# A change to a kernel

A Trainium2 kernel in raw Bass. Each change is traced through the code before it is run; then its result is given, and at the end why.

## The inputs

From the reference program:

~~~python
kernel_name = 'mk_macaron_d1_jaxref_r8_393d83'
_drawn_inputs = setup_inputs
def setup_inputs(seed: int=0):
    np.random.seed(seed)
    _w = jnp.asarray
    def _L0_attn_setup():
        import math
        import jax, jax.numpy as jnp
        import numpy as np
        BATCH, LENGTH, D_MODEL, D_STATE = (8, 256, 128, 64)
        DT_MIN, DT_MAX = (0.001, 0.1)
        key = jax.random.key(seed)
        k1, k2, k3, k4 = jax.random.split(key, 4)
        x = jax.random.normal(k1, (BATCH, LENGTH, D_MODEL), dtype=jnp.float32)
        log_dt = jax.random.uniform(k2, (D_MODEL,), dtype=jnp.float32) * (math.log(DT_MAX) - math.log(DT_MIN)) + math.log(DT_MIN)
        scale = 1.0 / math.sqrt(D_STATE)
        B = jax.random.normal(k3, (D_MODEL, D_STATE), dtype=jnp.float32) * scale
        C = jax.random.normal(k4, (D_MODEL, D_STATE), dtype=jnp.float32) * scale
        D = jnp.ones((D_MODEL,), dtype=jnp.float32)
        return {'x': x, 'log_dt': log_dt, 'B': B, 'C': C, 'D': D}
    _L0_attn_in = _L0_attn_setup()
    def _L0_ffn_setup():
        import jax, jax.numpy as jnp
        import numpy as np
        N_EMBD = 128
        N_EXPERTS = 8
        TOP_K = 2
        B, T = (4, 256)
        key = jax.random.key(seed)
        ks = jax.random.split(key, 8)
        C, E, H = (N_EMBD, N_EXPERTS, 4 * N_EMBD)
        s_in = 1.0 / np.sqrt(C)
        s_hid = 1.0 / np.sqrt(H)
        x = jax.random.normal(ks[0], (B, T, C), dtype=jnp.float32)
        W1 = jax.random.uniform(ks[1], (E, C, H), minval=-s_in, maxval=s_in, dtype=jnp.float32)
        b1 = jax.random.uniform(ks[2], (E, H), minval=-s_in, maxval=s_in, dtype=jnp.float32)
        W2 = jax.random.uniform(ks[3], (E, H, C), minval=-s_hid, maxval=s_hid, dtype=jnp.float32)
        b2 = jax.random.uniform(ks[4], (E, C), minval=-s_hid, maxval=s_hid, dtype=jnp.float32)
        Wg = jax.random.uniform(ks[5], (C, E), minval=-s_in, maxval=s_in, dtype=jnp.float32)
        bg = jax.random.uniform(ks[6], (E,), minval=-s_in, maxval=s_in, dtype=jnp.float32)
        return {'x': x, 'W1': W1, 'b1': b1, 'W2': W2, 'b2': b2, 'Wg': Wg, 'bg': bg}
    _L0_ffn_in = _L0_ffn_setup()
    _d = {'L0_attn_x': _L0_attn_in['x'], 'L0_attn_log_dt': _L0_attn_in['log_dt'], 'L0_attn_B': _L0_attn_in['B'], 'L0_attn_C': _L0_attn_in['C'], 'L0_attn_D': _L0_attn_in['D'], 'L0_ffn_W1': _L0_ffn_in['W1'], 'L0_ffn_b1': _L0_ffn_in['b1'], 'L0_ffn_W2': _L0_ffn_in['W2'], 'L0_ffn_b2': _L0_ffn_in['b2'], 'L0_ffn_Wg': _L0_ffn_in['Wg'], 'L0_ffn_bg': _L0_ffn_in['bg']}
    _x0 = _d['L0_attn_x']
    _d['L0_attn_x'] = jax.random.normal(jax.random.fold_in(jax.random.key(seed), 1), (16, 256, 128), dtype=_x0.dtype)
    del _x0
    return _d
def setup_inputs(seed=0):
    import zlib
    import numpy as np
    out = dict(_drawn_inputs(seed))
    spreads = {'L0_attn_D': (1.0, 0.2)}
    factors = {'L0_attn_log_dt': 64.0,
     'L0_attn_B': 64.0,
     'L0_attn_C': 64.0,
     'L0_ffn_b1': 5.063,
     'L0_ffn_b2': 4.234}
    for name, (base, spread) in spreads.items():
        noise = np.random.default_rng([zlib.crc32(name.encode()), seed]).standard_normal(out[name].shape)
        drawn = base * np.exp(spread * noise) if base else spread * noise
        out[name] = jnp.asarray(drawn.astype(out[name].dtype))
    for name, factor in factors.items():
        out[name] = (out[name] * factor).astype(out[name].dtype)
    return out
~~~

## The kernel

This version passes the check below. Parts that the changes do not touch are left out, as marked.

~~~python
import concourse.bass as bass
from concourse import mybir
from contextlib import ExitStack
P = 128
BATCH, LENGTH, D = 16, 256, 128
N_STATE = 64
E, HID, TOP_K = 8, 512, 2
HC = HID // P
NT = BATCH * LENGTH // P
G = 2
TG = NT // G
# ... lines 12 to 24 stand in the diff
KPAD = LENGTH + P
CB = 32
TC = 16
T_PARTS = D // TC
T_PLACES = T_PARTS - 1
def toeplitz_place(part, g):
    return part if part not in (0, T_PARTS - 1) else (0 if part else (0 if g == 0 else 2))
def conv_blocks(g):
    return [0, 1, 2, 3] if g == 0 else [1, 2, 3, 0]
def run_rounds(eng, base, blocks, straight=False):
    if straight:
        for r in range(ROUNDS):
            blocks(base + r * ROUND, r, r == 0, r == ROUNDS - 1)
        return
    blocks(base, 0, True, False)
    with eng.Fori(1, ROUNDS - 1) as r:
        blocks(r * ROUND + base, r, False, False)
    blocks(base + (ROUNDS - 1) * ROUND, ROUNDS - 1, False, True)
def block_steps(base, end):
    return [(u, base + u) for u in range(NB - (ROUNDS - 1) * ROUND if end else ROUND)]
NORMS = {("router", 0, 0): TG, ("router", 0, 1): TG, ("conv_a", 1, 1): TG // 2, ("conv_b", 1, 1): TG // 2,
         ("router", 1, 0): TG, ("router", 1, 1): TG}
HALVES = {"conv_a": range(TG // 2), "conv_b": range(TG // 2, TG), "router": range(TG)}
# ... lines 48 to 58 stand in the diff
    F32, F16, BF16, I32, U32 = mybir.dt.float32, mybir.dt.float16, mybir.dt.bfloat16, mybir.dt.int32, mybir.dt.uint32
    ALU, ACT, AX = mybir.AluOpType, mybir.ActivationFunctionType, mybir.AxisListType
    RMAX = bass.bass_isa.ReduceOp.max
    with ExitStack() as ctx:
        def sb(name, shape, dt=F32):
            return ctx.enter_context(nc.sbuf_tensor(name, shape, dt))
        def sem(name):
# ... lines 66 to 77 stand in the diff
        b1rows = sb("b1rows", [P, P], F16)
        b2rows = sb("b2rows", [P, D], BF16)
        sel = sb("sel", [P, E * HC], F16)
        sel3 = sb("sel3", [P, E], F16)
# ... lines 82 to 84 left out
        ident16 = sb("ident16", [P, P], F16)
        before16 = sb("before16", [P, P], F16)
        ones16 = sb("ones16", [P, P], F16)
        back16 = sb("back16", [P, P], F16)
# ... lines 89 to 100 stand in the diff
        xnt = between[:, 1536:1536 + 2 * P].rearrange("p (a c) -> p a c", a=2)
        TE = TG * E
        mv = sb("mv", [P, NT, 2])
# ... lines 104 to 106 left out
        xm = sb("xm", [P, 2, D])
# ... lines 108 to 110 left out
        oh = sb("oh", [P, TOP_K, TE], F16)
        ohk = [oh[:, k, :].rearrange("p (t e) -> p t e", e=E) for k in range(TOP_K)]
        chosen = sb("chosen", [P, TOP_K, TE])
        slotf = sb("slotf", [P, TOP_K, TG])
        ohs = sb("ohs", [P, TG, E], F16)
# ... lines 116 to 122 left out
        cnti = sb("cnti", [P, E], I32)
        ends = sb("ends", [P, E])
        slots = sb("slots", [P, LAYERS * G, TOP_K, TG], I32)
        prob = sb("prob", [P, LAYERS * G, TOP_K, TG])
        et1 = between[0:1, 1024:1024 + NB * E].rearrange("p (j e) -> p j e", e=E)
        et2 = sb("et2", [1, NB])
        etab = sb("etab", [1, LAYERS * G * NB], I32)
        prio = sb("prio", [P, E])
# ... lines 131 to 138 stand in the diff
        def scratch(n):
            used[0] += n
            assert used[0] <= T_PLACES * TC * LENGTH
            return tview[:, used[0] - n:used[0]]
        w1st, w2st = scratch(E * HID), scratch(E * HID)
        w1chunk = lambda k: w1st.rearrange("p (e k q) -> p e k q", e=E, k=HC)[:, :, k, :]
        w2chunk = lambda k: w2st.rearrange("p (e k c) -> p e k c", e=E, k=HC)[:, :, k, :]
        w1part = lambda s, k: w1p[s][k].rearrange("p (e q) -> p e q", e=E)
# ... lines 147 to 153 stand in the diff
        kdiag = scratch(P)
        onesf = scratch(P)
        dcol = scratch(1)
        wparts = scratch(5)
        b1f, b2f = scratch(P), scratch(D)
        bank = [ctx.enter_context(nc.psum_tensor(f"bank{i}", [P, 512], F32)) for i in range(8)]
        HB, XB, YB = bank[0:4], bank[4:6], bank[6:8]
        CVB, CBK = HB, YB
        LG = XB[0]
        s_x = sems("s_x", 4)
        s_w1, s_w2, s_b1, s_b2, s_wg, s_s4 = (sem(n) for n in ("s_w1", "s_w2", "s_b1", "s_b2", "s_wg", "s_s4"))
        s_bzero = sem("s_bzero")
        s_zero = sem("s_zero")
        s_zfill = sem("s_zfill")
# ... lines 168 to 174 left out
        s_wready = sem("s_wready")
        s_kin = sem("s_kin")
# ... lines 177 to 183 stand in the diff
        s_kinv = sem("s_kinv")
        s_kinvc = sem("s_kinvc")
# ... lines 186 to 200 left out
        s_route = sem("s_route")
        s_scat = sems("s_scat", SC_SEMS)
        s_xs = sems("s_xs", XS_RING)
        s_xt = sem("s_xt")
        s_xtc = sem("s_xtc")
        s_h = sem("s_h")
        s_relu = sem("s_relu")
        s_hl = sem("s_hl")
# ... lines 209 to 216 stand in the diff
        s_revc = sem("s_revc")
        s_cv = sem("s_cv")
        s_cve = sem("s_cve")
        s_out = sem("s_out")
# ... lines 221 to 226 stand in the diff
            XQ = NT // 4
            sp.dma_start(xa[:, 0:XQ, :], x_t[:, 0:XQ, :]).then_inc(s_x[0], 16)
            sp.dma_start(xa[:, XQ:2 * XQ, :], x_t[:, XQ:2 * XQ, :]).then_inc(s_x[1], 16)
            sp.dma_start(wgs[:, :], wg).then_inc(s_wg, 16)
            sp.dma_start(bgs[:, :], bg.rearrange("(a e) -> a e", a=1).to_broadcast([P, E])).then_inc(s_wg, 16)
            sp.dma_start(xa[:, 2 * XQ:3 * XQ, :], x_t[:, 2 * XQ:3 * XQ, :]).then_inc(s_x[2], 16)
            sp.dma_start(xa[:, 3 * XQ:, :], x_t[:, 3 * XQ:, :]).then_inc(s_x[3], 16)
            sp.dma_start(w1st.rearrange("p (e h) -> p e h", e=E), w1.rearrange("e c h -> c e h")).then_inc(s_w1, 16)
            sp.dma_start(w2st.rearrange("p (j c) -> p j c", c=D),
                         w2.rearrange("e (k p) c -> p (e k) c", k=HC)).then_inc(s_w2, 16)
            def load_toeplitz(channel, count, place, signal):
# ... lines 238 to 264 stand in the diff
                        if toeplitz and start and u == ROUND - 1:
                            sp.wait_ge(s_kst, 16)
                            sp.wait_ge(s_kinvc, 1)
                        if toeplitz and not start and not end:
# ... lines 269 to 288 stand in the diff
            done = [0]
            def link(ins):
                done[0] += 1
# ... lines 292 to 297 stand in the diff
            nc.gpsimd.affine_select(out=ident[:, :], in_=ident[:, :], compare_op=ALU.not_equal, fill=1.0,
                                    base=0, pattern=[[-1, P]], channel_multiplier=1).then_inc(s_const, 1)
            link(nc.gpsimd.memset(ident16[:, :], 0.0))
            nc.gpsimd.affine_select(out=ident16[:, :], in_=ident16[:, :], compare_op=ALU.not_equal, fill=1.0,
                                    base=0, pattern=[[-1, P]], channel_multiplier=1).then_inc(s_const, 1)
# ... lines 303 to 308 stand in the diff
            link(nc.gpsimd.memset(before16[:, :], 1.0))
            nc.gpsimd.affine_select(out=before16[:, :], in_=before16[:, :], compare_op=ALU.is_gt, fill=0.0,
                                    base=0, pattern=[[1, P]], channel_multiplier=-1).then_inc(s_const, 1)
            link(nc.gpsimd.memset(segm[:, :, :], 1.0))
            nc.gpsimd.memset(segm[:, :, 0:1], 0.0).then_inc(s_const, 1)
            nc.gpsimd.iota(prio[:, :], pattern=[[-1, E]], base=E, channel_multiplier=0,
                           allow_small_or_imprecise_dtypes=True).then_inc(s_const, 1)
            nc.gpsimd.iota(tstart[:, :, :], pattern=[[BR, NB], [0, E]], base=0, channel_multiplier=0,
                           allow_small_or_imprecise_dtypes=True).then_inc(s_const, 1)
            nc.gpsimd.iota(nar, pattern=[[1, N_STATE]], base=1, channel_multiplier=0,
                           allow_small_or_imprecise_dtypes=True).then_inc(s_const, 1)
            nc.gpsimd.iota(kramp, pattern=[[1, LENGTH]], base=0, channel_multiplier=0,
# ... lines 321 to 323 left out
            link(nc.gpsimd.affine_select(out=sel[:, :], in_=sel[:, :], compare_op=ALU.not_equal, fill=1.0,
                                         base=0, pattern=[[-1, E * HC]], channel_multiplier=1))
            nc.gpsimd.affine_select(out=sel[:, :], in_=sel[:, :], compare_op=ALU.not_equal, fill=1.0,
                                    base=-32, pattern=[[-1, E * HC]], channel_multiplier=1).then_inc(s_const, 1)
            link(nc.gpsimd.memset(sel3[:, :], 0.0))
            for row in (0, 32, 64):
                ins = nc.gpsimd.affine_select(out=sel3[:, :], in_=sel3[:, :], compare_op=ALU.not_equal, fill=1.0,
                                              base=-row, pattern=[[-1, E]], channel_multiplier=1)
                if row < 64:
                    link(ins)
# ... lines 334 to 394 stand in the diff
            act.dma_start(sbt, s4_b).then_inc(s_s4, 16)
            act.dma_start(sct, s4_c).then_inc(s_s4, 16)
# ... lines 397 to 404 stand in the diff
            for row in (0, 32, 64):
                act.dma_start(b2f[row:row + E, :], b2).then_inc(s_b2, 16)
            LOWER, UPPER = range(TG // 2), range(TG // 2, TG)
            def normalise(kind, layer, g, tiles=None):
                def copy(m):
# ... lines 410 to 412 left out
                    nc.scalar.activation(xnt[:, m % 2, :], CBK[m % 2][:, 0:P], ACT.Copy).then_inc(s_xntc, 1)
                gate_tile = lg_of(layer, g) * TG
                tiles = HALVES[kind] if tiles is None else tiles
                for i in tiles:
                    n = norm_base(kind, layer, g) + i - HALVES[kind][0]
# ... lines 418 to 420 left out
                    if kind == "router" and i >= XN_RING:
                        act.wait_ge(s_xnt, gate_tile + i - XN_RING + 1)
                    nc.scalar.activation(xn[:, n % XN_RING, :], xa[:, g * TG + i, :], ACT.Identity,
                                         scale=rstd[:, i:i + 1], bias=nmr[:, i:i + 1]).then_inc(s_xn, 1)
                    if kind == "router" and i > tiles[0]:
                        copy(gate_tile + i - 1)
                if kind == "router":
                    copy(gate_tile + tiles[-1])
            def router_exps(layer, g):
                q = lg_of(layer, g)
# ... lines 431 to 433 left out
                nc.scalar.activation(m2[:, :], mt[:, :], ACT.Exp).then_inc(s_rexp, 1)
            def reversed_copies(g):
# ... lines 436 to 443 stand in the diff
                    nc.scalar.activation(w1part(0, k), w1chunk(k), ACT.Copy,
                                         scale=wsc[:, 2:3]).then_inc(s_wh, 1)
                for k in range(HC):
                    nc.scalar.activation(w2part(0, k), w2chunk(k), ACT.Copy,
                                         scale=wsc[:, 3:4]).then_inc(s_wh, 1)
            def kernel_power(n):
                nc.scalar.activation(kexp[:, bass.ds(n, 1), :].rearrange("p a l -> p (a l)"), kramp, ACT.Exp,
                                     scale=loga[:, bass.ds(n, 1)]).then_inc(s_kexp, 1)
            def experts(layer, g, kernel=False):
                base = lg_of(layer, g) * NB
                def copy_xt(n, v):
                    act.wait_ge(s_xt, n + 1)
                    if not first(n, 2):
                        act.wait_ge(s_h, 2 * n - 2)
                    nc.scalar.activation(xt[:, v % 2, :], XB[v % 2][:, 0:BR].bitcast(F16), ACT.Copy).then_inc(s_xtc, 1)
# ... lines 459 to 463 left out
                        nc.scalar.activation(hh[:, v % 2, j * 512:(j + 1) * 512], HB[2 * (v % 2) + j][:, :],
                                             ACT.Relu).then_inc(s_relu, 1)
# ... lines 466 to 472 stand in the diff
                copy_xt(base, base)
                def blocks(n0, r, start, end):
# ... lines 475 to 481 stand in the diff
                        if powers:
                            kernel_powers(u, 0)
                        relu(n0 + u, v)
                        if powers:
                            kernel_powers(u, 1)
                        if not start or u:
                            output(n0 + u - 1, v - 1)
                run_rounds(act, base, blocks)
                output(base + NB - 1, base + NB - 1)
# ... lines 491 to 493 left out
            act.wait_ge(s_kt, 1)
            nc.scalar.activation(th, dta, ACT.Tanh, scale=0.5).then_inc(s_ac, 1)
            router_exps(0, 0)
            normalise("router", 0, 1, LOWER)
# ... lines 498 to 500 left out
            act.wait_ge(s_kt, 2)
            experts(0, 0, kernel=True)
# ... lines 503 to 514 left out
        def _(dve):
            V = nc.vector
            done = [0]
            def link(ins):
                done[0] += 1
                ins.then_inc(s_chain, 1)
                dve.wait_ge(s_chain, done[0])
            def x_loaded(t):
                if t % (NT // 4) == 0:
                    dve.wait_ge(s_x[t // (NT // 4)], 16)
# ... lines 525 to 553 left out
            def split_tiles(kind, layer, g, tiles=None):
                tiles = HALVES[kind] if tiles is None else tiles
# ... lines 556 to 565 left out
            def route(layer, g, beside=()):
# ... lines 567 to 587 left out
                V.tensor_tensor(ohs[:, :, :], ohk[0], ohk[1], ALU.add).then_inc(s_oh, 1)
# ... lines 589 to 591 left out
                before = CBK[0][:, 0:TE].rearrange("p (t e) -> p t e", e=E)
# ... lines 593 to 603 left out
                dve.wait_ge(s_xl, norm_base("router", layer, g) + TG)
# ... lines 605 to 613 left out
                V.tensor_copy(slots[:, q, :, :], slotf[:, :, :]).then_inc(s_route, 1)
# ... lines 615 to 619 left out
            def weight_maxima(i):
                st, half = (w1st, w2st)[i // 2], E * HID // 2
# ... lines 622 to 630 left out
            def bias_rows():
# ... lines 632 to 637 left out
                V.tensor_tensor(wsc[:, 7:8], wsc[:, 2:3], wsc[:, 3:4], ALU.mult).then_inc(s_kin, 1)
# ... lines 639 to 643 left out
                link(V.tensor_scalar(b2f, b2f, wsc[:, 7:8], None, ALU.mult))
                for rows in (96, 64, 32):
                    if rows < 96:
                        link(V.tensor_tensor(b2f[0:rows, :], b2f[0:rows, :], b2rows[0:rows, :], ALU.subtract))
                    link(V.tensor_copy(b2rows[0:rows, :], b2f[0:rows, :]))
            def weights_low(part, chunk, scale, i, ks):
                for k in ks:
                    dve.wait_ge(s_wh, i * HC + k + 1)
                    V.scalar_tensor_tensor(part(1, k), chunk(k), scale, part(0, k),
                                           ALU.mult, ALU.subtract).then_inc(s_wready, 1)
            def kernel_rates():
                dve.wait_ge(s_const, 17)
                dve.wait_ge(s_ac, 1)
                V.tensor_scalar(dta, nar, dtt, -0.5, ALU.mult, ALU.mult).then_inc(s_kt, 1)
                dve.wait_ge(s_kt, 1)
            def kernel_arguments():
# ... lines 660 to 662 left out
                link(V.tensor_scalar(rden, th, -1.0, 1.0, ALU.mult, ALU.add))
                link(V.reciprocal(kw, rden))
                link(V.scalar_tensor_tensor(rden, th, -4.0, kw, ALU.mult, ALU.mult))
                link(V.tensor_tensor(rden, rden, rn, ALU.mult))
                link(V.tensor_tensor(rden, rden, sbt, ALU.mult))
# ... lines 668 to 682 stand in the diff
                link(V.tensor_scalar(kal.bitcast(I32), kmx.bitcast(I32), EXPONENT, EXPONENT, ALU.bitwise_and, ALU.bitwise_xor))
                link(V.tensor_scalar(kiv.bitcast(I32), kmx.bitcast(I32), EXPONENT, None, ALU.bitwise_and))
                link(V.tensor_scalar(kiv, kiv, 0.5, None, ALU.mult))
                V.tensor_scalar(kdiag, ident[:, :], kiv, None, ALU.mult).then_inc(s_kdiag, 1)
                link(V.tensor_scalar(kpad[:, P:, 0], kacc, kal, None, ALU.mult))
                V.scalar_tensor_tensor(kpad[:, P:, 1], kacc, kal, kpad[:, P:, 0], ALU.mult, ALU.subtract).then_inc(s_kpad, 1)
            def experts(layer, g, kernel=False, beside=None):
                base = lg_of(layer, g) * NB
                def split(n, v):
                    for j in range(2):
                        half = slice(j * 512, (j + 1) * 512)
                        dve.wait_ge(s_relu, 2 * n + j + 1)
                        V.scalar_tensor_tensor(hl[:, v % 2, half], HB[2 * (v % 2) + j][:, :], 0.0, hh[:, v % 2, half],
                                               ALU.max, ALU.subtract).then_inc(s_hl, 1)
                def output(n, v):
                    dve.wait_ge(s_ya, n + 1)
                    y = YB[v % 2][:, :].rearrange("p (a s c) -> p a s c", a=2, s=2)
# ... lines 700 to 712 stand in the diff
                output(base + NB - 1, base + NB - 1)
# ... lines 714 to 726 stand in the diff
                    combine(1, 0, [i - 1])
            BATCH_TILES = 4
            def first_conv_input(i):
                if i == 0:
                    dve.wait_ge(s_kinv, 1)
                    V.tensor_copy(kinv[:, :], CBK[1][:, 0:D]).then_inc(s_kinvc, 1)
                if 1 <= i <= TG:
                    combine(0, 0, [i - 1])
                b, step = divmod(i - 1 - BATCH_TILES, BATCH_TILES)
                if 0 <= b < TG // BATCH_TILES:
# ... lines 737 to 742 left out
                    if step >= 2:
# ... lines 744 to 748 left out
                        for i, c in enumerate(two):
                            ins = V.tensor_scalar(xm[:, i, :], xa[:, c, :], rstd[:, c:c + 1], nmr[:, c:c + 1],
# ... lines 751 to 756 left out
            def old_parts_scattered(groups):
                for k in range(SC_SEMS):
                    dve.wait_ge(s_scat[k], 16 * groups * (TG * TOP_K // SC_SEMS))
# ... lines 760 to 762 left out
            def conv_output(g, order):
                for i in order:
                    cb = conv_blocks(g)[i]
                    n = g * (D // CB) + i
                    dve.wait_ge(s_cv, n + 1)
                    tmp = cvt[:, n % 2, :].rearrange("p (t c) -> p t c", c=CB)
                    scale = kinv[:, cb * CB:(cb + 1) * CB].rearrange("p (a c) -> p a c", a=1).to_broadcast([P, TG, CB])
                    V.tensor_tensor(tmp, CVB[n % 4][:, :].rearrange("p (t c) -> p t c", c=CB), scale, ALU.mult).then_inc(s_cve, 1)
                    dve.wait_ge(s_cve, n + 1)
                    dst = xa[:, g * TG:(g + 1) * TG, cb * CB:(cb + 1) * CB]
                    link(V.tensor_tensor(dst, dst, tmp, ALU.add))
            ALL, LOWER, UPPER, BLOCKS = range(TG), range(TG // 2), range(TG // 2, TG), range(D // CB)
            statistics(0, LOWER, x_loaded)
            deviations(0, LOWER)
# ... lines 777 to 786 left out
            split_tiles("router", 0, 1, LOWER)
# ... lines 788 to 794 left out
            scale_prob(0, 2)
            experts(0, 0, kernel=True)
# ... lines 797 to 813 stand in the diff
            split_tiles("router", 1, 0)
            route(1, 0, beside=(lambda: conv_output(1, [0]), lambda: conv_output(1, [1])))
            conv_output(1, [2, 3])
            for cols in (LOWER, UPPER):
# ... lines 818 to 824 left out
            combine(1, 1, ALL)
        @block.tensor
        def _(pe):
            def mm(o, a, b, start, stop):
                return nc.tensor.matmul(o, lhsT=a, rhs=b, start=start, stop=stop)
            def logits(layer, g):
                q = lg_of(layer, g)
                def product(n):
                    t = n - q * TG
                    pe.wait_ge(s_xntc, n + 1)
                    mm(LG[:, t * E:(t + 1) * E], xnt[:, n % 2, :], wgs[:, :], True, True).then_inc(s_gate, 1)
                if q:
                    pe.wait_ge(s_route, q)
                if layer:
                    pe.wait_ge(s_revc, G * (TG // 2))
                for t in range(TG):
# ... lines 841 to 845 left out
                    nc.tensor.transpose(CBK[n % 2][:, 0:P], xn[:, m % XN_RING, :], ident[:, :]).then_inc(s_xnt, 1)
# ... lines 847 to 858 left out
            def experts(layer, g, prepare_output=None):
                base = lg_of(layer, g) * NB
                pe.wait_ge(s_route, (layer + 1) * G)
                def front(n, v):
                    pe.wait_ge(s_xs[v % XS_RING], (n - v % XS_RING) * (16 // XS_RING) + 16)
# ... lines 864 to 870 left out
                    last.then_inc(s_xt, 1)
                def hidden(n, v, e):
                    pe.wait_ge(s_xtc, n + 1)
                    xh, xl = xt[:, v % 2, 0:BR], xt[:, v % 2, BR:2 * BR]
                    for j in range(2):
# ... lines 876 to 878 left out
                        row = sel[:, bass.ds(e * HC + 2 * j, 2)].rearrange("p (k a) -> p k a", a=1).to_broadcast([P, 2, BR])
# ... lines 880 to 887 left out
                def output(n, v, e):
                    pe.wait_ge(s_hl, 2 * n + 2)
                    if not first(n, 2):
                        pe.wait_ge(s_yc, n - 1)
# ... lines 892 to 898 left out
                    row = b2rows[:, :].rearrange("p (a c) -> p a c", a=1).to_broadcast([P, 2, D])
                    mm(b[:, :, 0, :], sel3[:, bass.ds(e, 1)].to_broadcast([P, P]), row, False, True).then_inc(s_y, 1)
# ... lines 901 to 903 left out
                def blocks(n0, r, start, end):
# ... lines 905 to 907 left out
                    pe.load(er[0:len(steps)], etab[0:1, bass.ds(n0, len(steps))])
                    before = None if start else value(ep)
                    for u, v in steps:
                        if not (end and (u, v) == steps[-1]):
                            front(n0 + u + 1, v + 1)
                        e = value(er[u])
                        hidden(n0 + u, v, e)
                        if prepare_output and start and u == 1:
                            prepare_output()
                        if not start or u:
                            output(n0 + u - 1, v - 1, before)
                        before = e
                run_rounds(pe, base, blocks)
                output(base + NB - 1, base + NB - 1, value(er[len(block_steps(base, True)) - 1]))
            def reverse(g):
                pe.wait_ge(s_yc, G * NB)
                for i in range(TG // 2):
# ... lines 925 to 928 left out
                    else:
                        kind = "conv_a" if 2 * i < TG // 2 else "conv_b"
# ... lines 931 to 938 stand in the diff
                    cb = conv_blocks(g)[i]
                    n = g * (D // CB) + i
# ... lines 941 to 943 left out
                    for c in range(CB):
                        d = cb * CB + c
                        part = d // TC
                        if d == 0 and g == 0:
                            pe.wait_ge(s_toep, 16 * (ROUNDS - 2) * ROUND)
                        if d == D - TC and g == 0:
# ... lines 950 to 952 left out
                        at = toeplitz_place(part, g) * TC + d % TC
# ... lines 954 to 956 left out
                        xh, xl = xhl[:, a:z, 0, d], xhl[:, a:z, 1, d]
                        xh0, xl0 = xhl[:, a:z:2, 0, d], xhl[:, a:z:2, 1, d]
                        o, o1 = b[:, :, c], b[:, 1::2, c]
                        mm(o, th0, xh, True, False)
                        mm(o, th0, xl, False, False)
# ... lines 962 to 973 left out
            def kernel_scales():
                pe.wait_ge(s_kdiag, 1)
                pe.wait_ge(s_yc, NB)
                mm(CBK[1][:, 0:D], onesf, kdiag, True, True).then_inc(s_kinv, 1)
# ... lines 978 to 993 left out
def kernel(**inputs):
# ... lines 995 to 1008 left out
~~~

## The check

Each version is built for the chip and then run in the instruction-level simulator with its race detector on. The run must end, and the outputs must be finite and agree with the reference within bounds. A version can fail by a data race, a semaphore race, a deadlock, NaN or inf, wrong values, a read of memory that it has not written, or a refusal by the build. The simulator fills memory that was never written with NaN and refuses most reads of bytes that still belong to an earlier tile. The race detector takes semaphore waits and drains, with what follows from them, as order. Queue order serves between TensorE's matmuls and transposes, except in the row-tile case below; on another engine it does not order a compute instruction's write after an earlier compute instruction's read, whatever the distance. It also counts as data races, when nothing orders them, two engines on one PSUM bank and 32-partition quadrant, reads included; two matmuls from different row tiles of one tiling mode into one bank and quadrant; and two Pool instructions in which different Q7 cores both read or both write the same 16 partitions, the cores being counted from each operand's start partition. A wait on an engine's compute instruction covers its earlier compute instructions. Most reads of SBUF or PSUM bytes last written under another tensor's name are refused, padding included.

## Change 1, to the kernel above

~~~diff
--- before.py
+++ after.py
@@ -12,13 +12,14 @@
 BR = 2 * P
 ROUND = 4
 NB = (TG * P * TOP_K - E) // BR + E
+ROW = 2 * D + 2
+SPARE = NB * BR
 ROUNDS = -(-NB // ROUND)
 STATES_PER_BLOCK = N_STATE // ((ROUNDS - 2) * ROUND)
 LAYERS = 2
 EPS = 1e-5
 LOG_FLOOR = -23.025850929940457
 XS_RING, YS_RING, XN_RING, YG_RING = 4, 2, 4, 4
-KSUM = 8
 TINY = 1e-15
 SC_SEMS = 8
 EXPONENT = 0x7F800000
@@ -48,11 +49,6 @@
 def norm_base(kind, layer, g):
     keys = list(NORMS)
     return sum(NORMS[k] for k in keys[:keys.index((kind, layer, g))])
-def gather_ring(q):
-    return 2 * YG_RING if q % G == G - 1 else YG_RING
-def gather_count(q, t):
-    r = t % gather_ring(q)
-    return t // gather_ring(q) + 1 + sum(TG // gather_ring(p) for p in range(q) if r < gather_ring(p))
 def first(n, count):
     return isinstance(n, int) and n < count
 def macaron_kernel(nc, x, log_dt, s4_b, s4_c, s4_d, w1, b1, w2, b2, wg, bg, out):
@@ -66,12 +62,14 @@
             return ctx.enter_context(nc.semaphore(name))
         def sems(name, n):
             return [sem(f"{name}{i}") for i in range(n)]
-        slot_x = [nc.dram_tensor(f"slot_x{g}", [NB * BR, 2 * D], F16, kind="Internal").ap() for g in range(G)]
-        slot_y = [[nc.dram_tensor(f"slot_y{l}{g}", [NB * BR, D], F32, kind="Internal").ap()
+        slot_x = [nc.dram_tensor(f"slot_x{g}", [NB * BR, ROW], F16, kind="Internal").ap() for g in range(G)]
+        pair_y = [[nc.dram_tensor(f"pair_y{l}{g}", [SPARE + TOP_K * TG * P, D], F32, kind="Internal").ap()
                    for g in range(G)] for l in range(LAYERS)]
         kern_d = nc.dram_tensor("kern_d", [P, 2 * KPAD], F16, kind="Internal").ap()
         xa = sb("xa", [P, NT, D])
-        xhl = sb("xhl", [P, NT, 2, D], F16)
+        xrow = sb("xrow", [P, NT, ROW], F16)
+        xparts = xrow[:, :, 0:2 * D]
+        xhl = xparts.rearrange("p t (s c) -> p t s c", s=2)
         w1p = [[sb(f"w1p{s}{k}", [P, E * P], F16) for k in range(HC)] for s in range(2)]
         w2p = [sb(f"w2p{k}", [P, E * 2 * D], F16) for k in range(HC)]
         toep = sb("toep", [P, T_PLACES * TC, 2 * LENGTH], F16)
@@ -89,12 +87,14 @@
         kinv = sb("kinv", [P, D])
         wsc = sb("wsc", [P, 8])
         wmax = sb("wmax", [P, 2])
-        xs = sb("xs", [P, XS_RING, 2, 2 * D], F16)
+        xs = sb("xs", [P, XS_RING, 2, ROW], F16)
         xt = sb("xt", [P, 2, 2 * BR], F16)
         hsplit = sb("hsplit", [P, 4, HC * BR], F16)
         hh, hl = hsplit[:, 0:2, :], hsplit[:, 2:4, :]
         ysb = sb("ysb", [P, YS_RING, 2, D])
         yg = sb("yg", [P, YG_RING, TOP_K, D])
+        ids = sb("ids", [P, TOP_K, TG], I32)
+        spare = sb("spare", [P, 2 * NB, 1], I32)
         between = hsplit[:, :, :].rearrange("p a b -> p (a b)").bitcast(F32)
         cvt = between[:, 0:1024].rearrange("p (a b) -> p a b", a=2)
         xn = between[:, 1024:1024 + XN_RING * D].rearrange("p (a c) -> p a c", a=XN_RING)
@@ -131,8 +131,6 @@
         segm = sb("segm", [P, E, TG], F16)
         one8 = sb("one8", [P, E])
         tstart = sb("tstart", [1, NB, E], F16)
-        ygs = [yg[:, r, :, :] for r in range(YG_RING)] + \
-              [xs[:, r, :, :].rearrange("p a c -> p (a c)").bitcast(F32).rearrange("p (k c) -> p k c", k=TOP_K) for r in range(XS_RING)]
         zero16 = xt[:, 0, 0:2 * D]
         tview = toep[:, :, :].rearrange("p a b -> p (a b)").bitcast(F32)
         used = [0]
@@ -147,7 +145,7 @@
         w2part = lambda s, k: w2p[k].rearrange("p (e s c) -> p e s c", e=E, s=2)[:, :, s, :]
         kramp = scratch(LENGTH)
         kexp = scratch(N_STATE * LENGTH).rearrange("p (n l) -> p n l", n=N_STATE)
-        kacc, kaccp = scratch(LENGTH), scratch(LENGTH)
+        kacc = scratch(LENGTH)
         kpad = scratch(KPAD).bitcast(F16).rearrange("p (k s) -> p k s", s=2)
         nar, dta, loga, th, rden, rn, kw, sbt, sct = (scratch(N_STATE) for _ in range(9))
         ldt, dtt, kmx, kal, kiv = (scratch(1) for _ in range(5))
@@ -177,7 +175,6 @@
         s_kt = sem("s_kt")
         s_kexp = sem("s_kexp")
         s_kacc = sem("s_kacc")
-        s_kaccp = sem("s_kaccp")
         s_kpad = sem("s_kpad")
         s_kst = sem("s_kst")
         s_kdiag = sem("s_kdiag")
@@ -209,8 +206,8 @@
         s_y = sem("s_y")
         s_ya = sem("s_ya")
         s_yc = sem("s_yc")
-        s_yst = sems("s_yst", YS_RING)
-        s_yg = [sems(f"s_yg{k}", 2 * YG_RING) for k in range(TOP_K)]
+        s_yst = [sems(f"s_yst{a}", YS_RING) for a in range(2)]
+        s_yg = [sems(f"s_yg{g}", YG_RING) for g in range(G)]
         s_part = sem("s_part")
         s_comb = sem("s_comb")
         s_rev = sem("s_rev")
@@ -221,6 +218,17 @@
         x_t = x.rearrange("b (h p) c -> p (b h) c", p=P)
         out_t = out.rearrange("b (h p) c -> p (b h) c", p=P)
         lg_of = lambda layer, g: layer * G + g
+        def outputs_of_tile(eng, layer, g, t):
+            q = lg_of(layer, g)
+            if t == 0:
+                for a in range(2):
+                    for r in range(YS_RING):
+                        eng.wait_ge(s_yst[a][r], 16 * len([n for n in range((q + 1) * NB) if n % YS_RING == r]))
+            n = q * TG + t
+            if n >= YG_RING:
+                eng.wait_ge(s_comb, n - YG_RING + 1)
+            rows = pair_y[layer][g][SPARE:, :].rearrange("(k t p) c -> p t k c", k=TOP_K, p=P)[:, t, :, :]
+            eng.dma_start(yg[:, n % YG_RING, :, :], rows).then_inc(s_yg[g][n % YG_RING], 16)
         block = ctx.enter_context(nc.Block())
         @block.sync
         def _(sp):
@@ -238,27 +246,20 @@
                 src = bass.AP(kern_d.tensor, 2, [[2, P], [2 * KPAD, P], [1, 2 * LENGTH]])
                 sp.dma_start(toep[:, bass.ds(place, count), :], src[:, bass.ds(channel, count), :]).then_inc(signal, 16)
             TD = T_PLACES * TC // ((ROUNDS - 2) * ROUND)
-            STORE_LAG = ROUND
             def expert_io(layer, g, toeplitz=False):
                 base = lg_of(layer, g) * NB
                 for k in range(SC_SEMS):
                     sp.wait_ge(s_scat[k], 16 * (lg_of(layer, g) + 1) * (TG * TOP_K // SC_SEMS))
-                def rows_of(scratch, n, base=base):
-                    return scratch[bass.ds((n - base) * BR, BR), :].rearrange("(a p) c -> p a c", p=P)
                 def load(n, v):
                     if not first(n, XS_RING):
                         sp.wait_ge(s_xt, n - (XS_RING - 1))
-                    sp.dma_start(xs[:, v % XS_RING, :, :], rows_of(slot_x[g], n)).then_inc(s_xs[v % XS_RING], 16)
-                def store(n, v, g=g, base=base):
-                    sp.wait_ge(s_yc, n + 1)
-                    sp.dma_start(rows_of(slot_y[layer][g], n, base), ysb[:, v % YS_RING, :, :]).then_inc(s_yst[v % YS_RING], 16)
+                        for a in range(2):
+                            sp.wait_ge(s_yst[a][v % YS_RING], (n - v % YS_RING) * (16 // YS_RING) - (XS_RING // YS_RING - 1) * 16)
+                    rows = slot_x[g][bass.ds((n - base) * BR, BR), :].rearrange("(a p) c -> p a c", p=P)
+                    sp.dma_start(xs[:, v % XS_RING, :, :], rows).then_inc(s_xs[v % XS_RING], 16)
                 def blocks(n0, r, start, end):
                     for u, v in block_steps(base, end):
                         load(n0 + u, v)
-                        if not start:
-                            store(n0 + u - STORE_LAG, v)
-                        elif g:
-                            store(n0 + u - STORE_LAG, v, g - 1, base - NB)
                         if toeplitz and start and u == 2:
                             sp.wait_ge(s_kpad, 1)
                             sp.dma_start(kern_d, kpad.rearrange("p k s -> p (k s)")).then_inc(s_kst, 16)
@@ -269,20 +270,32 @@
                             c = (r - 1) * (ROUND * TD) + u * TD
                             load_toeplitz(c, TD, c, s_toep)
                 run_rounds(sp, base, blocks)
-                if g == G - 1:
-                    for n in range(base + NB - STORE_LAG, base + NB):
-                        store(n, n)
+            def load_outputs(layer, tiles):
+                for t in tiles:
+                    outputs_of_tile(sp, layer, G - 1, t)
             expert_io(0, 0)
             expert_io(0, 1, toeplitz=True)
+            sp.wait_ge(s_zero, 2)
+            sp.wait_ge(s_xt, G * NB)
+            for g in range(G):
+                sp.dma_start(slot_x[g].rearrange("(t p) c -> p t c", p=P)[:, :, 2 * D:], spare[:, :, :].bitcast(F16)).then_inc(s_zfill, 16)
+            load_outputs(0, range(TG // 2))
             sp.wait_ge(s_cv, 1)
             load_toeplitz(D - TC, TC, 0, s_tlast)
+            load_outputs(0, range(TG // 2, TG))
             sp.wait_ge(s_cv, D // CB + 1)
             load_toeplitz(0, TC, 2 * TC, s_tagain)
             for g in range(G):
                 expert_io(1, g)
-            for t in range(NT):
+            for t in range(TG):
                 sp.wait_ge(s_comb, NT + t + 1)
                 sp.dma_start(out_t[:, t, :], xa[:, t, :]).then_inc(s_out, 16)
+            for t in range(TG + 2):
+                if t < TG:
+                    load_outputs(1, [t])
+                if t >= 2:
+                    sp.wait_ge(s_comb, NT + TG + t - 1)
+                    sp.dma_start(out_t[:, TG + t - 2, :], xa[:, TG + t - 2, :]).then_inc(s_out, 16)
             sp.wait_ge(s_out, 16 * NT)
         @block.gpsimd
         def _(pool):
@@ -292,6 +305,7 @@
                 ins.then_inc(s_id, 1)
                 pool.wait_ge(s_id, done[0])
             nc.gpsimd.memset(zero16, 0.0).then_inc(s_zero, 1)
+            nc.gpsimd.iota(spare[:, :, :], pattern=[[P, 2 * NB], [0, 1]], base=0, channel_multiplier=1).then_inc(s_zero, 1)
             nc.gpsimd.memset(b1f, 0.0).then_inc(s_bzero, 1)
             nc.gpsimd.memset(b2f, 0.0).then_inc(s_bzero, 1)
             link(nc.gpsimd.memset(ident[:, :], 0.0))
@@ -303,6 +317,7 @@
             link(nc.gpsimd.memset(back16[:, :], 0.0))
             nc.gpsimd.affine_select(out=back16[:, :], in_=back16[:, :], compare_op=ALU.not_equal, fill=1.0,
                                     base=1 - P, pattern=[[1, P]], channel_multiplier=1).then_inc(s_const, 1)
+            nc.gpsimd.iota(ids[:, :, :], pattern=[[TG * P, TOP_K], [P, TG]], base=SPARE, channel_multiplier=1).then_inc(s_zero, 1)
             nc.gpsimd.memset(ones16[:, :], 1.0).then_inc(s_const, 1)
             nc.gpsimd.memset(onesf, 1.0).then_inc(s_const, 1)
             nc.gpsimd.memset(one8[:, :], 1.0).then_inc(s_const, 1)
@@ -334,61 +349,50 @@
             ins.then_inc(s_const, 1)
             nc.gpsimd.memset(b1rows[:, :], 0.0).then_inc(s_const, 1)
             nc.gpsimd.memset(b2rows[:, :], 0.0).then_inc(s_const, 1)
-            def scatter(layer, g):
+            HALF = TG // 2
+            def scatter(layer, g, order):
                 q = lg_of(layer, g)
-                pool.wait_ge(s_route, q + 1)
-                for t in range(TG):
-                    if q == 0 and t == 2:
+                for i in order:
+                    k, t = divmod(i, TG)
+                    if i == 0:
+                        pool.wait_ge(s_route, q + 1)
+                        pool.wait_ge(s_zfill, 16 * G * (layer + 2))
+                    if i % HALF == 0:
+                        rows = xrow[:, g * TG + t:g * TG + t + HALF, 2 * D:].bitcast(I32)
+                        link(nc.gpsimd.tensor_copy(rows, ids[:, k, t:t + HALF].rearrange("p (t a) -> p t a", a=1)))
+                    if q == 0 and i == 4:
                         pool.wait_ge(s_wmax, 1)
                         nc.gpsimd.partition_all_reduce(wmax[:, :], wsc[:, 0:2], P, RMAX).then_inc(s_wall, 1)
-                    for k in range(TOP_K):
-                        i = t * TOP_K + k
-                        uses = q * (TG * TOP_K // SC_SEMS) + i // SC_SEMS
-                        if uses:
-                            pool.wait_ge(s_scat[i % SC_SEMS], 16 * uses)
-                        pool.indirect_dma_start(
-                            out=slot_x[g],
-                            out_offset=bass.IndirectOffsetOnAxis(ap=slots[:, q, k, t:t + 1].bitcast(U32), axis=0),
-                            in_=xhl[:, g * TG + t, :, :].rearrange("p s c -> p (s c)"), in_offset=None).then_inc(s_scat[i % SC_SEMS], 16)
-            def kernel_sum():
-                pool.wait_ge(s_kt, 2)
-                acc = kexp[:, N_STATE // 2:N_STATE // 2 + KSUM, :]
-                for n in range(N_STATE // 2, N_STATE, KSUM):
-                    pool.wait_ge(s_kexp, 2 * (n - N_STATE // 2 + KSUM))
-                    states = kexp[:, n:n + KSUM, :]
-                    weights = kw[:, n:n + KSUM].rearrange("p (n a) -> p n a", a=1).to_broadcast([P, KSUM, LENGTH])
-                    link(nc.gpsimd.tensor_tensor(states, states, weights, ALU.mult))
-                    if n > N_STATE // 2:
-                        link(nc.gpsimd.tensor_tensor(acc, acc, states, ALU.add))
-                half = KSUM // 2
-                while half > 1:
-                    link(nc.gpsimd.tensor_tensor(acc[:, 0:half, :], acc[:, 0:half, :], acc[:, half:2 * half, :], ALU.add))
-                    half //= 2
-                nc.gpsimd.tensor_tensor(kaccp, acc[:, 0, :], acc[:, 1, :], ALU.add).then_inc(s_kaccp, 1)
-            def gather(layer, g):
-                q = lg_of(layer, g)
-                for u in range(YS_RING):
-                    pool.wait_ge(s_yst[u], 16 * len([n for n in range((q + 1) * NB) if n % YS_RING == u]))
-                for t in range(TG):
-                    ring = gather_ring(q)
-                    before = q * TG + max(t - ring + 1, 0)
-                    if before:
-                        pool.wait_ge(s_comb, before)
-                    for k in range(TOP_K):
-                        pool.indirect_dma_start(
-                            out=ygs[t % ring][:, k, :], out_offset=None, in_=slot_y[layer][g],
-                            in_offset=bass.IndirectOffsetOnAxis(ap=slots[:, q, k, t:t + 1].bitcast(U32), axis=0),
-                        ).then_inc(s_yg[k][t % ring], 16)
-            pool.wait_ge(s_zfill, 16 * G)
-            scatter(0, 0)
-            scatter(0, 1)
-            kernel_sum()
-            gather(0, 0)
-            gather(0, 1)
-            scatter(1, 0)
-            scatter(1, 1)
-            gather(1, 0)
-            gather(1, 1)
+                    uses = q * (TG * TOP_K // SC_SEMS) + i // SC_SEMS
+                    if uses:
+                        pool.wait_ge(s_scat[i % SC_SEMS], 16 * uses)
+                    pool.indirect_dma_start(
+                        out=slot_x[g],
+                        out_offset=bass.IndirectOffsetOnAxis(ap=slots[:, q, k, t:t + 1].bitcast(U32), axis=0),
+                        in_=xrow[:, g * TG + t, :], in_offset=None).then_inc(s_scat[i % SC_SEMS], 16)
+            def scatter_outputs(layer, g, i):
+                n = lg_of(layer, g) * NB + i
+                pool.wait_ge(s_yc, n + 1)
+                for a in range(2):
+                    row = xs[:, n % XS_RING, a, 2 * D:].bitcast(U32)
+                    pool.indirect_dma_start(
+                        out=pair_y[layer][g], out_offset=bass.IndirectOffsetOnAxis(ap=row, axis=0),
+                        in_=ysb[:, n % YS_RING, a, :], in_offset=None).then_inc(s_yst[a][n % YS_RING], 16)
+            pool.wait_ge(s_zero, 3)
+            scatter(0, 0, range(TG * TOP_K))
+            for layer in range(LAYERS):
+                if layer:
+                    scatter(1, 0, range(TG * TOP_K))
+                done_dmas = 0
+                for i in range(NB):
+                    upto = min(TG * TOP_K, 8 + 3 * i // 2)
+                    scatter(layer, 1, range(done_dmas, upto))
+                    done_dmas = upto
+                    scatter_outputs(layer, 0, i)
+                for i in range(NB):
+                    if i < TG:
+                        outputs_of_tile(pool, layer, 0, i)
+                    scatter_outputs(layer, 1, i)
         @block.scalar
         def _(act):
             act.dma_start(ldt, log_dt.rearrange("(d a) -> d a", a=1)).then_inc(s_s4, 16)
@@ -397,8 +401,11 @@
             act.dma_start(dcol, s4_d.rearrange("(d a) -> d a", a=1)).then_inc(s_s4, 16)
             act.wait_ge(s_zero, 1)
             for g in range(G):
-                act.dma_start(slot_x[g].rearrange("(t p) c -> p t c", p=P),
+                act.dma_start(slot_x[g].rearrange("(t p) c -> p t c", p=P)[:, :, 0:2 * D],
                               zero16.rearrange("p (a c) -> p a c", a=1).to_broadcast([P, 2 * NB, 2 * D])).then_inc(s_zfill, 16)
+            act.wait_ge(s_zero, 2)
+            for g in range(G):
+                act.dma_start(slot_x[g].rearrange("(t p) c -> p t c", p=P)[:, :, 2 * D:], spare[:, :, :].bitcast(F16)).then_inc(s_zfill, 16)
             act.wait_ge(s_bzero, 2)
             for row in (0, 32):
                 act.dma_start(b1f[row:row + E * HC, :], b1.rearrange("e (k q) -> (e k) q", k=HC)).then_inc(s_b1, 16)
@@ -436,8 +443,8 @@
                 for i in range(TG // 2):
                     n = g * (TG // 2) + i
                     act.wait_ge(s_rev, n + 1)
-                    nc.scalar.activation(xhl[:, 2 * n:2 * n + 2, :, :].rearrange("p t s c -> p (t s c)"),
-                                         CBK[n % 2][:, :], ACT.Copy).then_inc(s_revc, 1)
+                    nc.scalar.activation(xparts[:, 2 * n:2 * n + 2, :],
+                                         CBK[n % 2][:, :].rearrange("p (t r) -> p t r", t=2), ACT.Copy).then_inc(s_revc, 1)
             def weights_high():
                 act.wait_ge(s_kin, 1)
                 for k in range(HC):
@@ -466,7 +473,8 @@
                 def output(n, v):
                     act.wait_ge(s_y, n + 1)
                     if not first(n, YS_RING):
-                        act.wait_ge(s_yst[v % YS_RING], (n - v % YS_RING) * (16 // YS_RING))
+                        for a in range(2):
+                            act.wait_ge(s_yst[a][v % YS_RING], (n - v % YS_RING) * (16 // YS_RING))
                     nc.scalar.activation(ysb[:, v % YS_RING, :, :],
                                          YB[v % 2][:, :].rearrange("p (a s c) -> p a s c", a=2, s=2)[:, :, 0, :],
                                          ACT.Copy).then_inc(s_ya, 1)
@@ -475,7 +483,7 @@
                     powers = kernel and not start and not end
                     def kernel_powers(u, part):
                         for i in range(STATES_PER_BLOCK // 2):
-                            kernel_power(((r - 1) * ROUND + u) * (STATES_PER_BLOCK // 2) + i + part * (N_STATE // 2))
+                            kernel_power(((r - 1) * ROUND + u) * STATES_PER_BLOCK + part * (STATES_PER_BLOCK // 2) + i)
                     for u, v in block_steps(base, end):
                         if not (end and (u, v) == block_steps(base, end)[-1]):
                             copy_xt(n0 + u + 1, v + 1)
@@ -668,15 +676,13 @@
                 V.tensor_tensor(kw, rden, sct, ALU.mult).then_inc(s_kt, 1)
                 V.memset(kacc, 0.0).then_inc(s_kacc, 1)
                 dve.wait_ge(s_kt, 2)
-            def kernel_sum(n, i):
-                dve.wait_ge(s_kexp, 2 * (n - i) + i + 1)
+            def kernel_sum(n):
+                dve.wait_ge(s_kexp, n + 1)
                 dve.wait_ge(s_kacc, n + 1)
                 V.scalar_tensor_tensor(kacc, kexp[:, bass.ds(n, 1), :].rearrange("p a l -> p (a l)"),
                                        kw[:, bass.ds(n, 1)], kacc, ALU.mult, ALU.add).then_inc(s_kacc, 1)
             def kernel_rows():
-                dve.wait_ge(s_kacc, N_STATE // 2 + 1)
-                dve.wait_ge(s_kaccp, 1)
-                link(V.tensor_tensor(kacc, kacc, kaccp, ALU.add))
+                dve.wait_ge(s_kacc, N_STATE + 1)
                 link(V.tensor_tensor(kacc[:, 0:1], kacc[:, 0:1], dcol, ALU.add))
                 link(V.tensor_reduce(kmx, kacc, AX.X, ALU.max, apply_absolute_value=True))
                 link(V.tensor_scalar(kmx, kmx, 1e-30, None, ALU.max))
@@ -700,13 +706,16 @@
                     place = ysb[:, v % YS_RING, :, :]
                     V.tensor_tensor(place, y[:, :, 1, :], place, ALU.add).then_inc(s_yc, 1)
                 def blocks(n0, r, start, end):
+                    def sums(u, part):
+                        if kernel and not start and not end:
+                            for i in range(STATES_PER_BLOCK // 2):
+                                kernel_sum(((r - 1) * ROUND + u) * STATES_PER_BLOCK + part * (STATES_PER_BLOCK // 2) + i)
                     for u, v in block_steps(base, end):
+                        sums(u, 0)
                         split(n0 + u, v)
                         if not start or u:
                             output(n0 + u - 1, v - 1)
-                        if kernel and not start and not end:
-                            for i in range(STATES_PER_BLOCK // 2):
-                                kernel_sum(((r - 1) * ROUND + u) * (STATES_PER_BLOCK // 2) + i, i)
+                        sums(u, 1)
                         if beside:
                             beside(r * ROUND + u)
                 run_rounds(dve, base, blocks, straight=beside is not None)
@@ -714,13 +723,12 @@
             def combine(layer, g, tiles):
                 q = lg_of(layer, g)
                 for t in tiles:
-                    n, r = q * TG + t, t % gather_ring(q)
+                    n, r = q * TG + t, t % YG_RING
                     tile = xa[:, g * TG + t, :]
-                    dve.wait_ge(s_yg[0][r], gather_count(q, t) * 16)
-                    V.scalar_tensor_tensor(tile, ygs[r][:, 0, :], prob[:, q, 0, t:t + 1], tile, ALU.mult, ALU.add).then_inc(s_part, 1)
-                    dve.wait_ge(s_yg[1][r], gather_count(q, t) * 16)
+                    dve.wait_ge(s_yg[g][r], ((layer * TG + t) // YG_RING + 1) * 16)
+                    V.scalar_tensor_tensor(tile, yg[:, r, 0, :], prob[:, q, 0, t:t + 1], tile, ALU.mult, ALU.add).then_inc(s_part, 1)
                     dve.wait_ge(s_part, n + 1)
-                    V.scalar_tensor_tensor(tile, ygs[r][:, 1, :], prob[:, q, 1, t:t + 1], tile, ALU.mult, ALU.add).then_inc(s_comb, 1)
+                    V.scalar_tensor_tensor(tile, yg[:, r, 1, :], prob[:, q, 1, t:t + 1], tile, ALU.mult, ALU.add).then_inc(s_comb, 1)
                 dve.wait_ge(s_comb, n + 1)
             def combine_beside(i):
                 if 1 <= i <= TG:
@@ -797,17 +805,17 @@
             kernel_rows()
             experts(0, 1, beside=first_conv_input)
             old_parts_scattered(G)
-            for b in range(3):
-                combine(0, 1, LOWER[3 * b:3 * b + 3])
-                conv_output(0, [b])
+            combine(0, 1, LOWER)
             statistics(1, LOWER)
             deviations(1, LOWER)
-            conv_output(0, [3])
+            conv_output(0, [0])
             split_tiles("conv_a", 1, 1)
             combine(0, 1, UPPER)
             statistics(1, UPPER)
             deviations(1, UPPER)
+            conv_output(0, [1, 2])
             split_tiles("conv_b", 1, 1)
+            conv_output(0, [3])
             for cols in (LOWER, UPPER):
                 statistics(0, cols)
                 deviations(0, cols)
@@ -931,8 +939,7 @@
                         pe.wait_ge(s_xl, norm_base(kind, 1, g) + 2 * i - HALVES[kind][0] + 2)
                     if n >= 2:
                         pe.wait_ge(s_revc, n - 1)
-                    mm(CBK[n % 2][:, :], back16[:, :], xhl[:, t:t + 2, :, :].rearrange("p t s c -> p (t s c)"),
-                       True, True).then_inc(s_rev, 1)
+                    mm(CBK[n % 2][:, :].rearrange("p (t r) -> p t r", t=2), back16[:, :], xparts[:, t:t + 2, :], True, True).then_inc(s_rev, 1)
                 pe.wait_ge(s_revc, (g + 1) * (TG // 2))
             def conv(g, order):
                 for i in order:
~~~

### Trace

1. The diff in order:
- Constants: `ROW` = 258, `SPARE` = 5888; `KSUM` and the gather helpers go.
- DRAM: `slot_x` is [5888, 258]; `pair_y` is [9984, 128] per layer and group.
- SBUF: `xhl` becomes a view of `xrow`; `xs` rows widen; `ids` and `spare` are new; `ygs` and `kaccp` go.
- Semaphores: `s_kaccp` goes, `s_yst` becomes 2x2, `s_yg` 2x4.
- `outputs_of_tile` is new, run by SP for group 1 and Pool for group 0.
- SP: stores go, loads gain `s_yst` waits, tags are refilled, output loads are added.
- Pool: two iotas, tag copies, new scatter order, `scatter_outputs`.
- ACT: tag fills, reversed copy into `xparts`, two `s_yst` waits, new power order.
- DVE: all 64 states summed, new `combine` waits, `conv_output(0, ...)` moved.
- PE: the reverse matmul has 3-D operands.

2. Constants: TG=16, NB=(4096-8)//256+8=23, ROUNDS=6, STATES_PER_BLOCK=64//16=4. `spare` holds 128*j+p for j below 46, and row (j p) of `slot_x` is that same number, so an empty slot names its own row below 5888. `ids` holds 5888+2048k+128t+p, which matches `(k t p)` in `outputs_of_tile`; its maximum 9983 is the last row. Indices within one output scatter are therefore distinct, which avoids the duplicate-index loss that the Trainium skill's DMA page describes.

3. Legality of the views: a row is 516 bytes and the tag starts at byte 512, so every tag is 4-byte aligned. `bitcast(I32)` turns [P, 8, 2] into [P, 8, 1], strides of 258 halves being 129 words. The reverse output is 2x256 fp32, one bank. Pool touches SBUF only.

4. Can tags be overwritten while scatters read them? At i=16 the copy rewrites tiles 0 to 7, read by DMAs 0 to 7. Iterations 8 to 15 waited on `s_scat[0..7]` with `16 * uses`, uses = 1 for q=0, so those DMAs are complete. At i=24, iterations 16 to 23 have covered DMAs 8 to 15. Group 0 returns at q=2; q=1's i=0..7 had waited for q=0's last eight. The `link` on each copy orders it before its DMA. Ordered.

5. Initialisation: `s_zero` goes 1, 2, 3 on Pool; ACT waits 1 then 2, Pool waits 3. Two zero fills and two tag fills bring `s_zfill` to 64 = `16 * G * 2`. SP adds 32, giving layer 1's 96. Could the refill hit rows still being loaded? `sp.wait_ge(s_xt, G * NB)` is 46 transposed blocks, each after its `s_xs` wait; SP had also waited for both groups' scatters. Columns 0:256 and 256:258 are disjoint. Layer 1's empty slots thus get fresh tags, and their old values remain finite.

6. Does `scatter_outputs` read a tag before it arrives or after it is replaced? It waits `s_yc >= n+1`, which descends from PE's read of that xs block. Load n+4 waits on both `s_yst[a]`. For n=4 the target is 4*8-16=16, block 0. For n=27 it is 26*8-16=192, blocks 1,3,...,23, twelve of them. For n=91 it is 90*8-16=704, blocks up to 87. Each is exactly block n-4.

7. Semaphore sharing: block n+2's scatter increments the same `s_yst` as block n. ACT's output n+2 first waits `(n+2 - v%2)*8`, covering block n, and `s_yc` follows, so increments are serial. The same wait protects `ysb`. Separate semaphores for a=0 and a=1 keep the two simultaneous DMAs apart, as the skill's DMA page asks.

8. yg ring: tile n waits `s_comb >= n-3`, thus combine n-4. n=4 waits 1, n=16 waits 13, n=63 waits 60. The first load needs no prior reader. `combine` waits `((layer*16+t)//4+1)*16`: layer 0 t=15 gives 64, layer 1 t=0 gives 80, layer 1 t=15 gives 128, matching per-group increments. The t=0 branch waits for every scatter: 12 even and 11 odd blocks for q=0, 46 of each parity for q=3. No read of `pair_y` precedes its writes.

9. Is there a cycle in layer 0? Pool issues group 1's scatters up to 8, 9, 11, ... and reaches 32 at i=16, while SP needs only group 0's scatters to start. In the second loop, Pool at i=4 waits `s_comb` 1, made by DVE beside block 1; that needs tile 0's load, issued at i=0, and output 23, whose ysb slot was freed by block 21. At i=15, combine 11 occurs beside block 12, needing only earlier Pool items. SP at u=2 of group 1 waits `s_kpad`; load 25 needs only block 21's scatter, so DVE reaches `kernel_rows`.

10. Between layers: SP issues group 1 tiles 0 to 7, the last needing `s_comb` 20, reached after combine t=3. SP then waits `s_cv` 1. DVE's UPPER combine follows `conv_output(0, [0])`, which also needs only `s_cv` 1. Tiles 8 to 15 come after the last-part reload is issued. Conv outputs 1 and 2 precede the conv_b split and 3 follows; the former code had them all before conv_a, so PE's conv(0) cannot have required those splits. The left-out PE top-level order therefore does not matter here. Group 1's first conv bank reuse needs an earlier `s_cve`, which DVE supplies without needing group 1's result.

11. Powers: round 1 u=0 gives states 0,1 then 2,3; round 4 u=3 gives 60..63. DVE's `sums(u, 0)` needs ACT powers emitted before relu of the same block, and `sums(u, 1)` needs those emitted before ACT's output. `s_kacc` ends at 65 = `N_STATE + 1`. The Pool partial sum and its semaphore leave together.

12. End of kernel: SP stores group 0, then loads tile t and stores t-2 after `s_comb >= 32+16+t-1`, exactly combine t-2. Pool's group 0 loads of layer 1 are independent of that queue; group 0 tags in `xs` are still guarded. All 32 stores are counted in `s_out`.

13. Space: growth is 128+32+128+184=472 bytes per partition. The printed allocations reach roughly 204 KiB of the 208 KiB usable, and several small allocations are left out, so the total cannot be formed. This remains an uncertainty, not a printed fault.

14. Weighing: the riskiest access is Pool's indirect use of the tag inside `xs`, closed by `sp.wait_ge(s_yst[a][v % YS_RING], ...)` before the reload and by `pool.wait_ge(s_yc, n + 1)` before the read. No race, cycle or wrong index follows from the printed lines. The residual risk is SBUF space and hidden uses. The forecast is a pass.

Verdict before the run: it passes the check (chance of passing: 77 in 100).

### Result

The version passed the check.

## Why change 1 passed

A near version failed with a data race:

~~~text
RaceCondition: Single-core race (core 0)
WRITE(pair_y00) without proper synchronization with prior op WRITE(pair_y00) that updates s_yst00 to 32, but this WRITE only waited on s_yst00 >= 16. Both are SDMA packets (numbered per (queue, engine) ring, over the whole run, in the order their producers registered them): prior is packets on SWDGE queue 0 (qPoolDynamic) engines 8,9,10,11,12,13,14,15 (#47 on engine 0); current is packets on SWDGE queue 0 (qPoolDynamic) engines 0,1,2,3,4,5,6,7,8,9,10,11,12,13,14,15 (#48 on engine 0): the two DMAs spray these bytes over their engines differently (or the simulator does not know which engine move [cut]
[cut]
~~~

From that version to this one (the hunks that bear on the fault; 3 others are left out):

~~~diff
--- before.py
+++ after.py
@@ -14,4 +14,5 @@
 NB = (TG * P * TOP_K - E) // BR + E
 ROW = 2 * D + 2
+SPARE = NB * BR
 ROUNDS = -(-NB // ROUND)
 STATES_PER_BLOCK = N_STATE // ((ROUNDS - 2) * ROUND)
@@ -63,5 +64,5 @@
             return [sem(f"{name}{i}") for i in range(n)]
         slot_x = [nc.dram_tensor(f"slot_x{g}", [NB * BR, ROW], F16, kind="Internal").ap() for g in range(G)]
-        pair_y = [[nc.dram_tensor(f"pair_y{l}{g}", [1 + TOP_K * TG * P, D], F32, kind="Internal").ap()
+        pair_y = [[nc.dram_tensor(f"pair_y{l}{g}", [SPARE + TOP_K * TG * P, D], F32, kind="Internal").ap()
                    for g in range(G)] for l in range(LAYERS)]
         kern_d = nc.dram_tensor("kern_d", [P, 2 * KPAD], F16, kind="Internal").ap()
@@ -94,5 +95,5 @@
         yg = sb("yg", [P, YG_RING, TOP_K, D])
         ids = sb("ids", [P, TOP_K, TG], I32)
-        zid = sb("zid", [P, ROW - 2 * D], F16)
+        spare = sb("spare", [P, 2 * NB, 1], I32)
         between = hsplit[:, :, :].rearrange("p a b -> p (a b)").bitcast(F32)
         cvt = between[:, 0:1024].rearrange("p (a b) -> p a b", a=2)
@@ -131,5 +132,5 @@
         one8 = sb("one8", [P, E])
         tstart = sb("tstart", [1, NB, E], F16)
-        zero16 = xt[:, 0, 0:ROW]
+        zero16 = xt[:, 0, 0:2 * D]
         tview = toep[:, :, :].rearrange("p a b -> p (a b)").bitcast(F32)
         used = [0]
@@ -227,6 +228,6 @@
             if n >= YG_RING:
                 eng.wait_ge(s_comb, n - YG_RING + 1)
-            rows = pair_y[layer][g][1:, :].rearrange("(k t p) c -> p t k c", k=TOP_K, p=P)[:, t, :, :]
-            eng.dma_start(yg[:, n % YG_RING, :, :], rows).then_inc(s_yg[n % YG_RING], 16)
+            rows = pair_y[layer][g][SPARE:, :].rearrange("(k t p) c -> p t k c", k=TOP_K, p=P)[:, t, :, :]
+            eng.dma_start(yg[:, n % YG_RING, :, :], rows).then_inc(s_yg[g][n % YG_RING], 16)
         block = ctx.enter_context(nc.Block())
         @block.sync
@@ -278,6 +279,5 @@
             sp.wait_ge(s_xt, G * NB)
             for g in range(G):
-                sp.dma_start(slot_x[g].rearrange("(t p) c -> p t c", p=P)[:, :, 2 * D:],
-                             zid[:, :].rearrange("p (a c) -> p a c", a=1).to_broadcast([P, 2 * NB, ROW - 2 * D])).then_inc(s_zfill, 16)
+                sp.dma_start(slot_x[g].rearrange("(t p) c -> p t c", p=P)[:, :, 2 * D:], spare[:, :, :].bitcast(F16)).then_inc(s_zfill, 16)
             load_outputs(0, range(TG // 2))
             sp.wait_ge(s_cv, 1)
@@ -306,5 +306,5 @@
                 pool.wait_ge(s_id, done[0])
             nc.gpsimd.memset(zero16, 0.0).then_inc(s_zero, 1)
-            nc.gpsimd.memset(zid[:, :], 0.0).then_inc(s_zero, 1)
+            nc.gpsimd.iota(spare[:, :, :], pattern=[[P, 2 * NB], [0, 1]], base=0, channel_multiplier=1).then_inc(s_zero, 1)
             nc.gpsimd.memset(b1f, 0.0).then_inc(s_bzero, 1)
             nc.gpsimd.memset(b2f, 0.0).then_inc(s_bzero, 1)
@@ -318,5 +318,5 @@
             nc.gpsimd.affine_select(out=back16[:, :], in_=back16[:, :], compare_op=ALU.not_equal, fill=1.0,
                                     base=1 - P, pattern=[[1, P]], channel_multiplier=1).then_inc(s_const, 1)
-            nc.gpsimd.iota(ids[:, :, :], pattern=[[TG * P, TOP_K], [P, TG]], base=1, channel_multiplier=1).then_inc(s_zero, 1)
+            nc.gpsimd.iota(ids[:, :, :], pattern=[[TG * P, TOP_K], [P, TG]], base=SPARE, channel_multiplier=1).then_inc(s_zero, 1)
             nc.gpsimd.memset(ones16[:, :], 1.0).then_inc(s_const, 1)
             nc.gpsimd.memset(onesf, 1.0).then_inc(s_const, 1)
@@ -402,6 +402,9 @@
             act.wait_ge(s_zero, 1)
             for g in range(G):
-                act.dma_start(slot_x[g].rearrange("(t p) c -> p t c", p=P),
-                              zero16.rearrange("p (a c) -> p a c", a=1).to_broadcast([P, 2 * NB, ROW])).then_inc(s_zfill, 16)
+                act.dma_start(slot_x[g].rearrange("(t p) c -> p t c", p=P)[:, :, 0:2 * D],
+                              zero16.rearrange("p (a c) -> p a c", a=1).to_broadcast([P, 2 * NB, 2 * D])).then_inc(s_zfill, 16)
+            act.wait_ge(s_zero, 2)
+            for g in range(G):
+                act.dma_start(slot_x[g].rearrange("(t p) c -> p t c", p=P)[:, :, 2 * D:], spare[:, :, :].bitcast(F16)).then_inc(s_zfill, 16)
             act.wait_ge(s_bzero, 2)
             for row in (0, 32):
~~~

The delicate place is the output scatter. Each block issues one DMA per half on its own semaphore, and nothing orders one scatter against the next two. That is sound only if no two of them name one row of `pair_y`. Here `iota(spare[:, :, :], pattern=[[P, 2 * NB], [0, 1]], base=0, channel_multiplier=1)` gives every empty slot its own row below 5888. The filled slots carry `ids` from `base=SPARE`, 5888 to 9983, one per token and choice. All destinations in one `pair_y` are therefore distinct.

The near version filled the tag columns from `zero16`, and from `zid` before layer 1, so every empty slot named row 0, the row its reads skipped with `pair_y[layer][g][1:, :]`. Its message shows two Pool-queue writes of `pair_y00`: the earlier brings `s_yst00` to 32, the later had waited only for 16. The earlier is likely the first half of block 2, the later a nearby scatter, the shared bytes likely row 0.

The rule comes from the message: two DMA writes to the same bytes must be ordered, here by a wait for the first one's full count. The Trainium skill's DMA page agrees that DMAs through one engine are not ordered. It also says that of indices repeated within one copying DMA one writer lands. Since no read takes row 0, the chip's results would likely not suffer; not run.

The trace in hindsight. The forecast was right. Step 2 decided it: "row (j p) of `slot_x` is that same number" and every tag in use from 5888 up give distinct rows. It drew the conclusion only "within one output scatter"; the same numbers cover different scatters, where the near version raced, and step 14 ranked the tag read in `xs` as riskiest instead. The recount holds for 16, 192 and 704 in step 6, 64, 80 and 128 in step 8, 65 in step 11 and 472 bytes in step 13. Step 10 rested on left-out lines for the PE order and the `s_cve` wait. The pass settles that doubt and the space doubt of step 13.

To carry over. When padding rows are scattered by index through several DMAs in flight, check that their dummy destinations are distinct across all those DMAs, even where no one reads the dummy rows.
